# A change to a kernel

A Trainium2 kernel in Tile. Each change is traced through the code before it is run; then its result is given, and at the end why.

## The inputs

The reference program's inputs, by name, type and shape:

~~~text
x: float32 [4, 1024, 256]
ctx_1024: float32 [4, 77, 256]
_lenS2: int32 [4]
L0_attn_ln_w: float32 [256]
L0_attn_ln_b: float32 [256]
L0_attn_Wq: float32 [256, 256]
L0_attn_Wk: float32 [256, 256]
L0_attn_Wv: float32 [256, 512]
L0_attn_conv_q: float32 [256, 4]
L0_attn_conv_k: float32 [256, 4]
L0_attn_conv_v: float32 [512, 4]
L0_attn_Wb: float32 [256, 4]
L0_attn_Wa: float32 [256, 4]
L0_attn_A_log: float32 [4]
L0_attn_dt_bias: float32 [4]
L0_attn_Wg: float32 [256, 512]
L0_attn_norm_w: float32 [128]
L0_attn_Wo: float32 [512, 256]
L0_xattn_Wq: float32 [256, 1024]
L0_xattn_Wk: float32 [256, 1024]
L0_xattn_Wv: float32 [256, 1024]
L0_xattn_Wo: float32 [1024, 256]
L0_xattn_q_norm_w: float32 [64]
L0_xattn_k_norm_w: float32 [64]
L0_ffn_router_w: float32 [8, 256]
L0_ffn_gate_w: float32 [8, 256, 512]
L0_ffn_gate_b: float32 [8, 512]
L0_ffn_up_w: float32 [8, 256, 512]
L0_ffn_up_b: float32 [8, 512]
L0_ffn_down_w: float32 [8, 512, 256]
L0_ffn_down_b: float32 [8, 256]
~~~

## The kernel

This version passes the check below. Parts that the changes do not touch are left out, as marked.

~~~python
from contextlib import ExitStack
from itertools import chain
import numpy as np
import concourse.bass as bass
import concourse.tile as tile
from concourse import mybir
from concourse._compat import with_exitstack
F32 = mybir.dt.float32
I32 = mybir.dt.int32
AF = mybir.ActivationFunctionType
ALU = mybir.AluOpType
AX = mybir.AxisListType
PSUM = bass.MemoryType.PSUM
P = 128
B, T, D = 4, 1024, 256
NS = T // P
KC = D // P
H, HK, HV = 4, 64, 128
DV = H * HV
NCH = (2 * D + DV) // P
NQK = 2 * D // P
KCONV = 4
HALO = KCONV - 1
XH, XD, SC = 16, 64, 77
XC = XH * XD // P
NE, FF = 8, 512
FC = FF // P
EPS = 1e-5
Q = 32
NQ = P // Q
NT = (2 * B * T + NE * (P - 1)) // P
STRIDE = B * T
NROW = NE * STRIDE + NE * P
EW = 2 * KC * FF + FC * D
B_G, B_U, B_D = 0, NE * FF, 2 * NE * FF
C_LNW, C_LNB = 0, KC
C_CONV = 2 * KC
C_XQ = C_CONV + NCH * KCONV
C_XK = C_XQ + 1
C_GB = C_XK + 1
C_UB = C_GB + NE * FC
NCOLS = C_UB + NE * FC
R_ALOG, R_DT, R_NW = 0, H, 2 * H
NROWS = 2 * H + HV
K_ID, K_LE, K_GT, K_NGE, K_ONE = range(5)
NSQ = 5
N_POS, N_PART, N_HEAD = 0, SC, SC + 1
N_LT = N_HEAD + 2
N_FREE = N_LT + NE * NE
N_STEP = N_FREE + NE
N_UNIT = N_STEP + max(NT, B * T // P)
NNARROW = N_UNIT + Q * Q // 2
def _consts():
# ... lines 54 to 61 left out
    narrow = np.zeros((P, NNARROW), np.float32)
    narrow[:, N_POS : N_POS + SC] = np.arange(SC)
    narrow[:, N_PART] = np.arange(P)
    narrow[:, N_HEAD : N_HEAD + 2] = k // XD == np.arange(2)
    e = np.arange(NE)
    narrow[:, N_LT : N_LT + NE * NE] = (e[None, :] < e[:, None]).reshape(-1)
    narrow[:, N_FREE : N_FREE + NE] = e * STRIDE - 1
    narrow[:, N_STEP:N_UNIT] = np.arange(N_UNIT - N_STEP) * P
    unit = np.eye(Q, dtype=np.float32).reshape(Q // 2, 2, Q)
    narrow[: P // 2, N_UNIT:] = unit[:, 0].reshape(-1)
    narrow[P // 2 :, N_UNIT:] = unit[:, 1].reshape(-1)
    return np.ascontiguousarray(sq.transpose(1, 0, 2)), narrow
@with_exitstack
def kernel_body(ctx: ExitStack, tc: tile.TileContext, a: dict, out: bass.AP):
    nc = tc.nc
    mm = nc.tensor.matmul
    def bc(ap, shape):
        return ap.to_broadcast(shape)
    const = ctx.enter_context(tc.tile_pool(name="const", bufs=1))
    keep = ctx.enter_context(tc.tile_pool(name="keep", bufs=1))
    ps_pool = ctx.enter_context(tc.tile_pool(name="ps", bufs=8, space=PSUM))
    def bank(name):
        return ps_pool.tile([P, 512], F32, tag="bank", name=name)
    sq = const.tile([P, NSQ, P], F32, name="sq")
    nc.sync.dma_start(out=sq, in_=a["consts"])
    nw = const.tile([P, NNARROW], F32, name="nw")
    nc.sync.dma_start(out=nw, in_=a["narrow"])
    cols = const.tile([P, NCOLS], F32, name="cols")
    nc.sync.dma_start(out=cols, in_=a["cols"])
    rows = const.tile([P, NROWS], F32, name="rows")
    nc.sync.dma_start(out=rows, in_=a["rows"])
    ident, le, gt, nge, ones = (sq[:, n, :] for n in (K_ID, K_LE, K_GT, K_NGE, K_ONE))
    rw = const.tile([P, KC, NE], F32, name="rw")
    nc.scalar.dma_start(out=rw, in_=a["rwT"].rearrange("(c p) e -> p c e", p=P))
    nhalf = const.tile([P, XH], F32, name="nhalf")
    nc.gpsimd.memset(nhalf, -0.5)
    phalf = const.tile([P, B], F32, name="phalf")
    nc.gpsimd.memset(phalf, 0.5)
    xs = []
    for i in range(NS):
        xt = keep.tile([P, B, D], F32, tag=f"xs{i}", name=f"xs{i}")
        nc.sync.dma_start(out=xt, in_=a["x"][:, i * P : (i + 1) * P, :].rearrange("b p d -> p b d"))
        xs.append(xt)
    xg = tc.dram_tile([NROW, D], F32, name="xg")
    yg = tc.dram_tile([NT * P, D], F32, name="yg")
    bd = tc.dram_tile([2 * NE * FC, P], F32, name="bd")
    pbr = bank("pbr")
    nc.tensor.transpose(pbr[0 : 2 * NE * FC, 0:P], cols[:, C_GB:NCOLS], ident)
    br = const.tile([2 * NE * FC, P], F32, name="br")
    nc.vector.tensor_copy(br, pbr[0 : 2 * NE * FC, 0:P])
    nc.sync.dma_start(out=bd, in_=br)
    zero = const.tile([P, 1, D], F32, name="zero")
    nc.gpsimd.memset(zero, 0.0)
    ab = tc.dram_tile([2 * NQ * B * H, Q * Q], F32, name="ab")
    ub = tc.dram_tile([2 * B * P, H * P], F32, name="ub")
    for j in range(2):
        nc.scalar.dma_start(
            out=ub[j * B * P : (j + 1) * B * P, :].rearrange("(p r) (c d) -> p (r c) d", p=P, d=D),
            in_=bc(zero, [P, B * H * P // D, D]),
        )
    def clear(i):
        n = NROW // NS
        nc.scalar.dma_start(
            out=xg[i * n : (i + 1) * n, :].rearrange("(p r) d -> p r d", p=P),
            in_=bc(zero, [P, n // P, D]),
        )
    def rsqrt(pool, src, n, eps, scale, name):
        r = pool.tile([P, n], F32, tag=name, name=name, bufs=4)
        nc.vector.tensor_scalar(r, src, scale, eps, ALU.mult, ALU.add)
        nc.gpsimd.tensor_tensor(r, r, nhalf[:, :n], ALU.pow)
        return r
    def layernorm(pool, dst, src, name):
        st = pool.tile([P, 6], F32, tag=f"st{name}", name=f"st{name}", bufs=4)
        mv = pool.tile([P, 2], F32, tag=f"mv{name}", name=f"mv{name}", bufs=4)
        nc.vector.bn_stats(st, src)
        nc.vector.bn_aggr(mv, st)
        r = rsqrt(pool, mv[:, 1:2], 1, EPS, 1.0, f"rs{name}")
        nc.vector.tensor_scalar(dst, src, mv[:, 0:1], r, ALU.subtract, ALU.mult)
    def interleave(*gens):
        gens = list(gens)
        while gens:
            for g in list(gens):
                if next(g, gens) is gens:
                    gens.remove(g)
    scan_scope, proj_scope = ExitStack(), ExitStack()
    wp = scan_scope.enter_context(tc.tile_pool(name="dw", bufs=1))
    wk = scan_scope.enter_context(tc.tile_pool(name="dwk", bufs=2))
    slab = scan_scope.enter_context(tc.tile_pool(name="dslab", bufs=2))
    pj = proj_scope.enter_context(tc.tile_pool(name="pj", bufs=1, side="right"))
    wqkv = pj.tile([P, KC, NCH * P], F32, name="wqkv")
    wba = pj.tile([P, KC, 2 * H], F32, name="wba")
# ... lines 153 to 159 left out
    wg = wp.tile([P, KC, DV], F32, name="wg")
    nc.scalar.dma_start(out=wg, in_=a["L0_attn_Wg"].rearrange("(c p) n -> p c n", p=P))
    wo = wp.tile([P, H, D], F32, name="wo")
    nc.scalar.dma_start(out=wo, in_=a["L0_attn_Wo"].rearrange("(h p) n -> p h n", p=P))
    pnw = bank("pnw")
    nc.tensor.transpose(pnw[:, 0:P], rows[:, R_NW : R_NW + HV], ident)
    nwc = wp.tile([P, 1], F32, name="nwc")
    nc.vector.tensor_scalar_mul(nwc, pnw[:, 0:1], HV**0.5)
# ... lines 168 to 170 left out
    nega = pj.tile([P, H], F32, name="nega")
# ... lines 172 to 174 left out
    for b in range(B):
        s = wp.tile([P, 2, 2 * HV], F32, tag=f"state{b}", name=f"state{b}")
        nc.gpsimd.memset(s, 0.0)
        state.append(s)
    before = []
    def convolve(dst, c, nT):
        w0 = C_CONV + c * KCONV
        for j in range(2):
            pp = bank("pp")
            for kc in range(KC):
                mm(
                    pp[:, 0 : 2 * (HALO + P)],
                    lhsT=wqkv[:, kc, c * P : (c + 1) * P],
                    rhs=nT[:, kc, 2 * j : 2 * j + 2, :].rearrange("p b t -> p (b t)"),
                    start=kc == 0,
                    stop=kc == KC - 1,
                )
            yield
            pre = pp[:, 0 : 2 * (HALO + P)].rearrange("p (b t) -> p b t", b=2)
            ch = dst[:, 2 * j : 2 * j + 2, :]
            nc.scalar.activation(ch, pre[:, :, 0:P], AF.Identity, scale=cols[:, w0 : w0 + 1])
            for n in range(1, KCONV):
                nc.vector.scalar_tensor_tensor(
                    ch, pre[:, :, n : n + P], cols[:, w0 + n : w0 + n + 1], ch, ALU.mult, ALU.add
                )
        nc.scalar.activation(dst, dst, AF.Silu)
    def project(i, made):
        nT = slab.tile([P, KC, B, HALO + P], F32, tag="nT", name="nT")
        if i:
            nc.gpsimd.tensor_copy(nT[:, :, :, 0:HALO], before[-1][:, :, :, P:])
        else:
            nc.gpsimd.memset(nT[:, :, :, 0:HALO], 0.0)
        before.append(nT)
        nrm = []
        for b in range(B):
            n = pj.tile([P, D], F32, tag="nrm", name="nrm", bufs=4)
            layernorm(slab, n, xs[i][:, b, :], "a")
            nrm.append(n)
        for c in range(KC):
            pt = bank("pt")
# ... lines 215 to 219 left out
            nc.vector.tensor_scalar(
                nT[:, c, :, HALO:],
                pt.rearrange("p (b t) -> p b t", b=B),
                cols[:, C_LNW + c : C_LNW + c + 1],
# ... lines 224 to 239 left out
        def small(name):
            return slab.tile([P, B, H], F32, tag=name, name=name)
# ... lines 242 to 266 left out
        for n, m in enumerate((le, gt, ones)):
            mm(
                pd[:, n * B * H : (n + 1) * B * H],
                lhsT=m,
                rhs=g.rearrange("p b h -> p (b h)"),
                start=True,
                stop=True,
            )
        yield
        ex = slab.tile([P, 3, B, H], F32, tag="ex", name="ex")
        nc.scalar.activation(ex.rearrange("p n b h -> p (n b h)"), pd[:, 0 : 3 * B * H], AF.Exp)
        el = slab.tile([P, B, 2], F32, tag="el", name="el")
        whole = ex[:, 2].rearrange("p b (r q) -> p b r q", q=2)
        for par in range(2):
            h0 = par * HK
            nc.vector.tensor_copy(el[h0 : h0 + HK], whole[h0 : h0 + HK, :, :, par])
        qw = slab.tile([P, B, 2, H], F32, tag="qw", name="qw")
        nc.vector.tensor_copy(qw[:, :, 0, :], ex[:, 0])
        nc.vector.tensor_scalar_mul(qw[:, :, 1, :], ex[:, 0], -1.0)
        kq = [slab.tile([P, 2, B, P], F32, tag=f"kq{r}", name="kq") for r in range(2)]
        pss = bank("pss")
        for r in range(2):
            for n in range(2):
                yield from convolve(kq[r][:, n], (1 - n) * 2 + r, nT)
                sqr = wk.tile([P, B, P], F32, tag="sqr", name="sqr", bufs=3)
                nc.scalar.activation(sqr, kq[r][:, n], AF.Square)
                yield
                for b in range(B):
                    o = (n * B + b) * H + 2 * r
                    mm(
                        pss[:, o : o + 2],
                        lhsT=sqr[:, b, :],
                        rhs=nw[:, N_HEAD : N_HEAD + 2],
                        start=True,
                        stop=True,
                    )
        yield
        eq, rk, ik, nb, cd = (small(n) for n in ("eq", "rk", "ik", "nb", "cd"))
        both = pss[:, 0 : 2 * B * H].rearrange("p (n b h) -> p n b h", n=2, b=B)
        nc.vector.tensor_scalar(eq, both[:, 1], 1e-6, EPS * HV * HK, ALU.add, ALU.mult)
        nc.vector.tensor_scalar_add(ik, both[:, 0], 1e-6)
        nc.vector.reciprocal(rk, ik)
        nc.gpsimd.tensor_tensor(ik, ik, bc(phalf.unsqueeze(2), [P, B, H]), ALU.pow)
        nc.vector.scalar_tensor_tensor(nb, beta, -1.0, rk, ALU.mult, ALU.mult)
        nc.vector.scalar_tensor_tensor(cd, ex[:, 1], -1.0, nb, ALU.mult, ALU.mult)
        made.update(nT=nT, kq=kq, g=g, nb=nb, cd=cd, ik=ik, eq=eq, el=el, qw=qw)
    def values(made):
        made["v"] = v = [slab.tile([P, B, P], F32, tag=f"v{c}", name="v") for c in range(H)]
        for c in range(H):
            yield from convolve(v[c], NQK + c, made["nT"])
    def work(name, shape, **kw):
        return wk.tile(shape, F32, tag=name, name=name, **kw)
    def prepare(i, b, made, t):
        g, kq = made["g"], made["kq"]
        ee = work("ee", [P, H, 2, P])
        nc.gpsimd.tensor_tensor(
            ee[:, :, 1, :], bc(le.unsqueeze(1), [P, H, P]), bc(g[:, b, :].unsqueeze(2), [P, H, P]), ALU.mult
        )
        yield
        pe = bank("pe")
        mm(pe, lhsT=gt, rhs=ee[:, :, 1, :], start=True, stop=True)
        nc.scalar.activation(ee[:, :, 0, :], pe.rearrange("p (h t) -> p h t", h=H), AF.Exp)
        nc.gpsimd.tensor_tensor(
            ee[:, :, 1, :], ee[:, :, 0, :], bc(nge.unsqueeze(1), [P, H, P]), ALU.mult
        )
        yield
        t["bp"] = bp = work("bp", [P, H, 2, P], bufs=6)
        for par in range(2):
            h0 = slice(par * HK, (par + 1) * HK)
            pk = bank("pk")
            for r in range(2):
                mm(
                    pk[:, r * 2 * P : (r + 1) * 2 * P],
                    lhsT=kq[r][h0, 0, b, :],
                    rhs=kq[r][h0, :, b, :],
                    start=True,
                    stop=True,
                )
            yield
            for r in range(2):
                h = 2 * r + par
                nc.vector.scalar_tensor_tensor(
                    bp[:, h],
                    pk[:, r * 2 * P : (r + 1) * 2 * P].rearrange("p (n t) -> p n t", n=2),
                    made["nb"][:, b, h : h + 1],
                    ee[:, h],
                    ALU.mult,
                    ALU.mult,
                )
        for j in range(NQ):
            r0 = ((i % 2) * NQ + j) * B * H + b * H
            nc.sync.dma_start(
                out=ab[r0 : r0 + H, :].rearrange("h (s t) -> s h t", s=Q),
                in_=bp[j * Q : (j + 1) * Q, :, 0, j * Q : (j + 1) * Q],
            )
    def blocks(i, parts):
        n = NQ * B * H
        am = slab.tile([P, Q, Q], F32, tag="am", name="am", bufs=1)
        for half in range(2):
            nc.sync.dma_start(
                out=am[half * n : (half + 1) * n].rearrange("p s t -> p (s t)"),
                in_=ab[(i % 2) * n : (i % 2 + 1) * n, :],
            )
        ut = slab.tile([P, Q // 2, Q], F32, tag="ut", name="ut", bufs=1)
        pr = slab.tile([P, Q // 2, Q], F32, tag="pr", name="pr", bufs=1)
        nc.gpsimd.tensor_copy(ut.rearrange("p r t -> p (r t)"), nw[:, N_UNIT:])
        yield
        for k in range(Q - 1):
            r, w = k // 2 + 1, Q - 1 - k
            nc.vector.tensor_tensor(
                pr[:, :r, :w],
                bc(ut[:, :r, k : k + 1], [P, r, w]),
                bc(am[:, k : k + 1, k + 1 :], [P, r, w]),
                ALU.mult,
            )
            nc.vector.tensor_tensor(
                ut[:, :r, k + 1 :], ut[:, :r, k + 1 :], pr[:, :r, :w], ALU.add
            )
            if k % 4 == 3:
                yield
        base = (i % 2) * B * P
        whole = ub[base : base + B * P, :].rearrange(
            "(b j r q) (h c) -> q j b h r c", b=B, j=NQ, q=2, h=H
        )
        for j in range(NQ):
            for half in range(2):
                p0 = half * n + j * B * H
                for b in range(B):
                    nc.sync.dma_start(
                        out=whole[half, j, b, :, :, j * Q : (j + 1) * Q],
                        in_=ut[p0 + b * H : p0 + (b + 1) * H],
                    )
        for b in range(B):
            parts[b]["tt"] = tt = work("tt", [P, H, P], bufs=5)
            nc.sync.dma_start(
                out=tt.rearrange("p h t -> p (h t)"), in_=ub[base + b * P : base + (b + 1) * P, :]
            )
    def invert(t):
        bp, tt = t["bp"], t["tt"]
        pw = bank("pw")
        for h in range(H):
            nc.tensor.transpose(pw[:, h * P : (h + 1) * P], tt[:, h, :], ident)
        yield
        tr = work("tr", [P, H, P])
        nc.scalar.copy(tr.rearrange("p h t -> p (h t)"), pw)
        lo, hi = slice(0, Q), slice(Q, 2 * Q)
        early, late = (slice(0, Q), slice(2 * Q, 3 * Q)), (slice(Q, 2 * Q), slice(3 * Q, P))
        pl = bank("pl")
        for h in range(H):
            for e, l in zip(early, late):
                mm(
                    pl[l, h * Q : (h + 1) * Q],
                    lhsT=bp[e, h, 0, l],
                    rhs=tr[e, h, e],
                    start=True,
                    stop=True,
                )
        yield
        p1 = work("p1", [P, H, P], bufs=3)
        for n, l in enumerate(late):
            (nc.scalar.copy if n else nc.vector.tensor_copy)(
                p1[l, :, 0:Q], pl[l, 0 : H * Q].rearrange("p (h t) -> p h t", h=H)
            )
        pu = bank("pu")
        for h in range(H):
            for e, l in zip(early, late):
                mm(
                    pu[e, h * Q : (h + 1) * Q],
                    lhsT=p1[l, h, 0:Q],
                    rhs=tt[l, h, l],
                    start=True,
                    stop=True,
                )
            mm(pu[hi, h * Q : (h + 1) * Q], lhsT=tt[hi, h, hi], rhs=p1[hi, h, 0:Q], start=True, stop=True)
        yield
        pu3 = pu[:, 0 : H * Q].rearrange("p (h t) -> p h t", h=H)
        nc.vector.tensor_copy(tr[hi, :, lo], pu3[hi])
        for n, (e, l) in enumerate(zip(early, late)):
            (nc.vector.tensor_copy if n else nc.scalar.copy)(tt[e, :, l], pu3[e])
        e, l = slice(0, P // 2), slice(P // 2, P)
        pl = bank("pl")
        for h in range(H):
            mm(pl[l, h * HK : (h + 1) * HK], lhsT=bp[e, h, 0, l], rhs=tr[e, h, e], start=True, stop=True)
        yield
        nc.vector.tensor_copy(p1[l, :, 0:HK], pl[l, 0 : H * HK].rearrange("p (h t) -> p h t", h=H))
        pu = bank("pu")
        for h in range(H):
            mm(pu[e, h * HK : (h + 1) * HK], lhsT=p1[l, h, 0:HK], rhs=tt[l, h, l], start=True, stop=True)
        yield
        nc.vector.tensor_copy(tt[e, :, l], pu[e, 0 : H * HK].rearrange("p (h t) -> p h t", h=H))
    def scan(i, b, made, t):
        tt, bp, nT, kq = t["tt"], t["bp"], made["nT"], made["kq"]
        pt = bank("ptok")
        for n in range(2):
            for r in range(2):
                c = 2 * n + r
                nc.tensor.transpose(pt[:, c * P : (c + 1) * P], kq[r][:, 1 - n, b, :], ident)
        pv = bank("pv")
        for c in range(H):
            nc.tensor.transpose(pv[:, c * P : (c + 1) * P], made["v"][c][:, b, :], ident)
        yield
        qk = work("qk", [P, 2 * H, HK])
        nc.vector.tensor_tensor(
            qk,
            pt.rearrange("p (h d) -> p h d", d=HK),
            bc(made["qw"][:, b].rearrange("p n h -> p (n h)").unsqueeze(2), [P, 2 * H, HK]),
            ALU.mult,
        )
# ... lines 475 to 492 left out
        for h in range(H):
            h0 = (h % 2) * HK
            mm(
                pwt[h0 : h0 + HK, (h // 2) * P : (h // 2 + 1) * P],
                lhsT=qk[:, H + h, :],
                rhs=tt[:, h, :],
                start=True,
                stop=True,
            )
        yield
        qdT = work("qdT", [P, 2, P])
        nc.scalar.copy(qdT.rearrange("p r t -> p (r t)"), pqd[:, 0 : 2 * P])
        wt = work("wt", [P, 2, P])
        nc.scalar.copy(wt.rearrange("p r t -> p (r t)"), pwt[:, 0 : 2 * P])
        py = bank("py")
        for h in range(H):
            mm(
                py[:, h * HV : (h + 1) * HV],
                lhsT=tt[:, h, :],
                rhs=vt[:, h, :],
                start=h == 0,
                stop=False,
            )
        for r in range(2):
            mm(
                py[:, r * 2 * HV : (r + 1) * 2 * HV],
                lhsT=wt[:, r, :],
                rhs=state[b][:, r, :],
                start=False,
                stop=r == 1,
            )
        yield
        y = work("y", [P, H, HV])
        nc.vector.tensor_copy(y.rearrange("p h v -> p (h v)"), py)
        po = bank("po")
# ... lines 528 to 535 left out
        for h in range(H):
            mm(
                po[:, h * HV : (h + 1) * HV],
                lhsT=bp[:, h, 1, :],
                rhs=y[:, h, :],
                start=False,
                stop=h == H - 1,
            )
        pst = bank("pst")
        for h in range(H):
            h0 = (h % 2) * HK
            mm(
                pst[h0 : h0 + HK, (h // 2) * HV : (h // 2 + 1) * HV],
                lhsT=kd[:, h, :],
                rhs=y[:, h, :],
                start=True,
                stop=True,
            )
        for h in range(H):
# ... lines 555 to 564 left out
        so = slab.tile([P, H], F32, tag="so", name="so", bufs=4)
# ... lines 566 to 579 left out
        nc.scalar.activation(sg, pg.rearrange("p (h v) -> p h v", h=H), AF.Silu)
        og = work("og", [P, H, HV])
        nc.vector.tensor_tensor(og, po3, bc(so.unsqueeze(2), [P, H, HV]), ALU.mult)
        nc.gpsimd.tensor_tensor(og, og, sg, ALU.mult)
        yield
        pot = bank("pot")
        for h in range(H):
            nc.tensor.transpose(pot[:, h * P : (h + 1) * P], og[:, h, :], ident)
        yield
        ot = work("ot", [P, H, P])
        nc.scalar.copy(ot.rearrange("p h t -> p (h t)"), pot)
        px = bank("px")
        for h in range(H):
            mm(px[:, 0:D], lhsT=ot[:, h, :], rhs=wo[:, h, :], start=h == 0, stop=h == H - 1)
        yield
        x1 = work("kd", [P, D])
        nc.vector.scalar_tensor_tensor(x1, xs[i][:, b, :], 2.0, px[:, 0:D], ALU.mult, ALU.add)
        layernorm(slab, xs[i][:, b, :], x1, "b")
    made = [{} for _ in range(NS)]
    parts = [[{} for _ in range(B)] for _ in range(NS)]
    def scans(i, *batches):
        return [scan(i, b, made[i], parts[i][b]) for b in batches]
    def prepared(i):
        gens = [prepare(i, b, made[i], parts[i][b]) for b in range(B)]
        return [chain(*gens[n::2]) for n in range(2)]
    def inverted(i):
        gens = [invert(parts[i][b]) for b in range(B)]
        return [chain(*gens[n::2]) for n in range(2)]
    interleave(project(0, made[0]))
    interleave(*prepared(0))
    interleave(blocks(0, parts[0]), values(made[0]))
    for i in range(NS):
        clear(i)
        if i + 1 == NS:
            break
        n = i + 1
        interleave(*inverted(i), project(n, made[n]))
        interleave(*prepared(n), *scans(i, 0, 1))
        interleave(blocks(n, parts[n]), *scans(i, 2, 3), values(made[n]))
    proj_scope.close()
    xw_scope, xkv_scope = ExitStack(), ExitStack()
    xkv = xkv_scope.enter_context(tc.tile_pool(name="xkv", bufs=1, side="right"))
    xwk = xkv.tile([P, KC, XH * XD], F32, name="xwk")
    xwv = xkv.tile([P, KC, XH * XD], F32, name="xwv")
    def xload(w, n):
        nc.sync.dma_start(out=w, in_=a[f"L0_xattn_{n}"].rearrange("(c p) n -> p c n", p=P))
    xload(xwk, "Wk")
    xload(xwv, "Wv")
    interleave(*inverted(i))
    interleave(*scans(i, 0, 1))
    interleave(*scans(i, 2, 3))
    scan_scope.close()
    xw = xw_scope.enter_context(tc.tile_pool(name="xw", bufs=1))
    xwq = xw.tile([P, KC, XH * XD], F32, name="xwq")
    xwo = xw.tile([P, XC, D], F32, name="xwo")
    xload(xwq, "Wq")
    xload(xwo, "Wo")
    x_scope = ExitStack()
    xk = x_scope.enter_context(tc.tile_pool(name="xk", bufs=1))
    xp = x_scope.enter_context(tc.tile_pool(name="xp", bufs=2))
    kbd = xk.tile([P, XC, B, 2 * SC], F32, name="kbd")
    nc.gpsimd.memset(kbd, 0.0)
    vs = xk.tile([SC, B, XH * XD], F32, name="vs")
    ctx_scope = ExitStack()
    cp = ctx_scope.enter_context(tc.tile_pool(name="cp", bufs=2))
    cx = cp.tile([SC, B, D], F32, name="cx", bufs=1)
    nc.sync.dma_start(out=cx, in_=a["ctx_1024"].rearrange("b s d -> s b d"))
    leni = cp.tile([P, B], I32, name="leni", bufs=1)
    nc.sync.dma_start(out=leni, in_=a["lens"])
    lens = xk.tile([P, B], F32, name="lens")
    nc.vector.tensor_copy(lens, leni)
    alive = xk.tile([SC, B], F32, name="alive")
    nc.vector.tensor_scalar(alive, lens[:SC], nw[:SC, N_PART : N_PART + 1], None, ALU.is_gt)
    bias = xk.tile([P, B, SC], F32, name="bias")
    for b in range(B):
# ... lines 655 to 657 left out
    wqk = xk.tile([P, 1], F32, name="wqk")
    nc.vector.tensor_tensor(wqk, cols[:, C_XQ : C_XQ + 1], cols[:, C_XK : C_XK + 1], ALU.mult)
    cT = cp.tile([P, KC, B * SC], F32, name="cT", bufs=1)
# ... lines 661 to 667 left out
    def context(b):
        def projected(w, j):
            ps = bank("pkv")
            for kc in range(KC):
                mm(
                    ps[:SC, :],
                    lhsT=cT[:, kc, b * SC : (b + 1) * SC],
                    rhs=w[:, kc, j * 512 : (j + 1) * 512],
                    start=kc == 0,
                    stop=kc == KC - 1,
                )
            return ps[:SC, :]
# ... lines 680 to 683 left out
        for j in range(2):
# ... lines 685 to 687 left out
            ksq = cp.tile([SC, XH // 2, XD], F32, tag="ksq", name="ksq")
            nc.scalar.activation(ksq, pk3, AF.Square)
            ks = cp.tile([SC, XH // 2], F32, tag="ks", name="ks")
            nc.vector.tensor_reduce(ks, ksq, AX.X, ALU.add)
            kr = cp.tile([SC, XH // 2], F32, tag="kr", name="kr")
# ... lines 693 to 695 left out
            kn = cp.tile([SC, XH // 2, XD], F32, tag="kn", name="kn", bufs=4)
# ... lines 697 to 716 left out
    xq = x_scope.enter_context(tc.tile_pool(name="xq", bufs=2))
    def queries(i, t):
        xT = xp.tile([P, KC, B * P], F32, tag="xT", name="xT", bufs=1)
# ... lines 720 to 727 left out
        t["qT"] = qT = xq.tile([P, XC, B * P], F32, tag="qT", name="qT")
        pss = bank("pss")
        for c in range(XC):
# ... lines 731 to 741 left out
            qsq = xp.tile([P, B * P], F32, tag="qsq", name="qsq")
# ... lines 743 to 752 left out
        ss = xp.tile([P, B, XH], F32, tag="qss", name="qss")
        nc.vector.tensor_copy(ss.rearrange("p b h -> p (b h)"), pss[:, 0 : B * XH])
        t["ss"] = ss
    def attend(i, b, t):
        rq = rsqrt(xp, t["ss"][:, b, :], XH, XD * EPS, 1.0, "rq")
        sc = xq.tile([P, XH, SC], F32, tag="sc", name="sc", bufs=4)
# ... lines 759 to 777 left out
        top = xp.tile([P, XH], F32, tag="top", name="top", bufs=4)
# ... lines 779 to 782 left out
        den = xp.tile([P, XH], F32, tag="den", name="den", bufs=4)
# ... lines 784 to 787 left out
        oT = xp.tile([P, XC, P], F32, tag="oT", name="oT", bufs=4)
        for g in range(4):
# ... lines 790 to 793 left out
            aT = xp.tile([SC, 4, P], F32, tag="aT", name="aT", bufs=3)
# ... lines 795 to 810 left out
        px = bank("pxo")
# ... lines 812 to 814 left out
        x2 = xp.tile([P, D], F32, tag="x2", name="x2")
# ... lines 816 to 820 left out
        ahead = [queries(i + 1, t[i + 1])] if i + 1 < NS else []
# ... lines 822 to 824 left out
    ek = ctx.enter_context(tc.tile_pool(name="ek", bufs=1))
    r_scope = ExitStack()
    rp = r_scope.enter_context(tc.tile_pool(name="rp", bufs=1, side="right"))
    wall = ek.tile([P, NE * EW], F32, name="wall")
# ... lines 829 to 835 left out
    ball = ek.tile([P, B_D + NE * D], F32, name="ball")
    nc.scalar.dma_start(out=ball[:, 0:B_D].rearrange("p (n c) -> p n c", c=P), in_=bc(bd.rearrange("(o n) c -> o n c", o=1), [P, 2 * NE * FC, P]))
    nc.scalar.dma_start(out=ball[:, B_D:], in_=bc(a["L0_ffn_down_b"].rearrange("(o e) d -> o (e d)", o=1), [P, NE * D]))
    def tiles():
        def t(name, shape, dt=F32):
            return rp.tile(shape, dt, name=name)
        full = t("full", [P, NE, T * B // P])
        nt, upto = t("nt", [P, NE]), t("upto", [P, NE])
        steps = nw[:, N_STEP : N_STEP + T * B // P].unsqueeze(1)
        count = t("count", [P, NE])
        nc.vector.tensor_tensor(count, free, nw[:, N_FREE : N_FREE + NE], ALU.subtract)
        nc.vector.tensor_tensor(
            full, bc(count.unsqueeze(2), [P, NE, T * B // P]), bc(steps, [P, NE, T * B // P]), ALU.is_gt
        )
        nc.vector.tensor_reduce(nt, full, AX.X, ALU.add)
        sq8 = t("sq8", [P, NE, NE])
        lt = nw[:, N_LT : N_LT + NE * NE].rearrange("p (e j) -> p e j", e=NE)
        nc.vector.tensor_tensor(sq8, bc(nt.unsqueeze(1), [P, NE, NE]), lt, ALU.mult)
        nc.vector.tensor_reduce(upto, sq8, AX.X, ALU.add)
        nc.vector.tensor_tensor(upto, upto, nt, ALU.add)
        past = t("past", [P, NT, NE])
        number = bc(nw[:, N_STEP : N_STEP + NT].unsqueeze(2), [P, NT, NE])
        nc.vector.scalar_tensor_tensor(
            past, number, 1.0 / P, bc(upto.unsqueeze(1), [P, NT, NE]), ALU.mult, ALU.is_ge
        )
        ex_, row = t("tex", [P, NT]), t("trow", [P, NT])
        nc.vector.tensor_reduce(ex_, past, AX.X, ALU.add)
        nc.vector.tensor_tensor(past, past, bc(nt.unsqueeze(1), [P, NT, NE]), ALU.mult)
        nc.vector.tensor_reduce(row, past, AX.X, ALU.add)
        nc.vector.scalar_tensor_tensor(
            row, row, -1.0 * P, nw[:, N_STEP : N_STEP + NT], ALU.mult, ALU.add
        )
        nc.vector.scalar_tensor_tensor(row, ex_, 1.0 * STRIDE, row, ALU.mult, ALU.add)
        nc.vector.tensor_scalar_min(ex_, ex_, NE - 1.0)
        ei, ri = (ek.tile([P, NT], I32, name=n) for n in ("ei", "ri"))
        nc.vector.tensor_copy(ei, ex_)
        nc.vector.tensor_copy(ri, row)
        n = NS * B * 2
        flat = at.rearrange("p i b k -> p (i b k)")
        gap = t("gap", [P, n, NE])
        behind = nw[:, N_FREE : N_FREE + NE]
        nc.vector.tensor_scalar(nt, nt, 1.0 * P, -1.0 * STRIDE, ALU.mult, ALU.add)
        nc.vector.scalar_tensor_tensor(
            gap, bc(flat.unsqueeze(2), [P, n, NE]), -1.0 * STRIDE, bc(behind.unsqueeze(1), [P, n, NE]), ALU.add, ALU.is_gt
        )
        nc.vector.tensor_tensor(gap, gap, bc(nt.unsqueeze(1), [P, n, NE]), ALU.mult)
        moved = t("moved", [P, n])
        nc.vector.tensor_reduce(moved, gap, AX.X, ALU.add)
        nc.vector.tensor_tensor(flat, flat, moved, ALU.add)
        nc.vector.tensor_copy(found, at)
        return ei, ri
    slots, found = (ek.tile([P, NS, B, 2], I32, name=n) for n in ("slots", "found"))
    at = ek.tile([P, NS, B, 2], F32, name="at")
    share = ek.tile([P, NS, B, 2], F32, name="share")
    free = ek.tile([P, NE], F32, name="free")
    nc.vector.tensor_copy(free, nw[:, N_FREE : N_FREE + NE])
    def route(i):
        xT = rp.tile([P, KC, B * P], F32, tag="xT", name="xT3")
# ... lines 894 to 911 left out
        pw = rp.tile([P, B, NE], F32, tag="pw", name="pw")
        red = rp.tile([P, B], F32, tag="red", name="red")
        def over(x):
            return bc(x.unsqueeze(2), [P, B, NE])
# ... lines 916 to 921 left out
        big, same = (rp.tile([P, B, NE, NE], F32, tag=n, name=n) for n in ("big", "same"))
# ... lines 923 to 928 left out
        rank = rp.tile([P, B, NE], F32, tag="rank", name="rank")
        nc.vector.tensor_reduce(rank, big, AX.X, ALU.add)
        sel = rp.tile([P, 3, B, NE], F32, tag="sel", name="sel")
# ... lines 932 to 934 left out
        got = rp.tile([P, B, 2, NE], F32, tag="got", name="got")
# ... lines 936 to 958 left out
        place = rp.tile([P, B, NE], F32, tag="place", name="place")
# ... lines 960 to 969 left out
        for b in range(B):
            for k in range(2):
                ins = nc.gpsimd.indirect_dma_start(
                    out=xg,
                    out_offset=bass.IndirectOffsetOnAxis(ap=slots[:, i, b, k : k + 1], axis=0),
                    in_=xs[i][:, b, :],
                    in_offset=None,
                )
                apart(ins, "scatter")
    def apart(ins, group):
        ins = getattr(ins, "ins", ins)
        tc.declare_no_dep(ins, group=group, reason="rows of its own")
        tc.add_to_no_dep_group(group, ins)
    for i in range(NS):
        route(i)
    ei, ri = tiles()
    r_scope.close()
    ep = ctx.enter_context(tc.tile_pool(name="ep", bufs=2))
    SP, PE, DVE = (mybir.EngineType.SP, mybir.EngineType.PE, mybir.EngineType.DVE)
    st = [{} for _ in range(NT)]
    def fetch(j):
        t = st[j]
        t["row"] = nc.values_load(
            ri[0:1, j : j + 1], engines=(SP,), min_val=0, max_val=NROW - P,
            skip_runtime_bounds_check_because="a row of its table",
        )
        t["x"] = ep.tile([P, D], F32, tag="mx", name="mx", bufs=4)
        nc.sync.dma_start(out=t["x"], in_=xg[bass.ds(t["row"], P), :])
    def turned(j):
        t = st[j]
        pt = bank("pmx")
        for c in range(KC):
            nc.tensor.transpose(pt[:, c * P : (c + 1) * P], t["x"][:, c * P : (c + 1) * P], ident)
        t["xT"] = ep.tile([P, KC, P], F32, tag="mxT", name="mxT", bufs=3)
        nc.scalar.copy(t["xT"].rearrange("p c n -> p (c n)"), pt[:, 0 : KC * P])
    def hidden(j):
# ... lines 1006 to 1020 left out
        sg = ep.tile([P, FF], F32, tag="sg", name="sge", bufs=2)
# ... lines 1022 to 1024 left out
        t["h"] = ep.tile([P, FF], F32, tag="mh", name="mh", bufs=2)
        nc.vector.tensor_tensor(t["h"], pu, sg, ALU.mult)
    def turn_h(j):
        t = st[j]
        pt = bank("pmh")
        for f in range(FC):
            nc.tensor.transpose(pt[:, f * P : (f + 1) * P], t["h"][:, f * P : (f + 1) * P], ident)
        t["hT"] = ep.tile([P, FC, P], F32, tag="mhT", name="mhT", bufs=2)
        nc.scalar.copy(t["hT"].rearrange("p c n -> p (c n)"), pt)
    def down(j):
        t = st[j]
        e = t["e"]
        px = bank("pdn")
# ... lines 1038 to 1045 left out
        y = ep.tile([P, D], F32, tag="my", name="my", bufs=3)
# ... lines 1047 to 1049 left out
        for step, ahead in ((fetch, 3), (hidden, 0), (turn_h, -1), (turned, 1), (down, -1)):
            if 0 <= j + ahead < NT:
                step(j + ahead)
    def combine(i):
        for b in range(B):
            x = xs[i][:, b, :]
            for k in range(2):
                g = ep.tile([P, D], F32, tag="part", name="part", bufs=4)
# ... lines 1058 to 1070 left out
_WHOLE = [
# ... lines 1072 to 1087 left out
def _laid_out(inputs):
    g = {k: np.asarray(v) for k, v in inputs.items()}
    def columns(v, n):
        return np.asarray(v).reshape(n, P).T
    conv = np.concatenate([g[f"L0_attn_conv_{n}"] for n in "qkv"], axis=0)
    cols = np.concatenate(
        [
# ... lines 1095 to 1097 left out
            np.tile(g["L0_xattn_q_norm_w"], P // XD).reshape(P, 1),
            np.tile(g["L0_xattn_k_norm_w"], P // XD).reshape(P, 1),
# ... lines 1100 to 1104 left out
    row = np.concatenate([g["L0_attn_A_log"], g["L0_attn_dt_bias"], g["L0_attn_norm_w"]])
    arrays = {k: g[k] for k in _WHOLE}
    arrays["cols"] = cols
    arrays["rows"] = np.tile(row[None, :], (P, 1))
    arrays["lens"] = np.tile(g["_lenS2"][None, :], (P, 1))
# ... lines 1110 to 1113 left out
def kernel(**inputs):
# ... lines 1115 to 1118 left out
    args = {
        k[3:]: nc.dram_tensor(k, v.shape, mybir.dt.from_np(v.dtype), kind="ExternalInput").ap()
        for k, v in arrays.items()
    }
    out = nc.dram_tensor("out_0", (B, T, D), F32, kind="ExternalOutput").ap()
# ... lines 1124 to 1128 left out
~~~

## The check

Each version is built for the chip and then run in the instruction-level simulator with its race detector on. The run must end, and the outputs must be finite and agree with the reference within bounds. A version can fail by a data race, a semaphore race, a deadlock, NaN or inf, wrong values, a read of memory that it has not written, or a refusal by the build. The simulator fills memory that was never written with NaN and refuses most reads of bytes that still belong to an earlier tile. Tile gives a tile its slot at its first write; tiles of one tag take their slots in the order in which the code first writes them, while other ready work may be reordered; a deadlock over slots is found when the kernel is built.

## Change 1, to the kernel above

~~~diff
--- before.py
+++ after.py
@@ -29,7 +29,7 @@
 Q = 32
 NQ = P // Q
 NT = (2 * B * T + NE * (P - 1)) // P
-STRIDE = B * T
+STRIDE = B * T + P
 NROW = NE * STRIDE + NE * P
 EW = 2 * KC * FF + FC * D
 B_G, B_U, B_D = 0, NE * FF, 2 * NE * FF
@@ -78,14 +78,13 @@
     def bc(ap, shape):
         return ap.to_broadcast(shape)
     const = ctx.enter_context(tc.tile_pool(name="const", bufs=1))
-    keep = ctx.enter_context(tc.tile_pool(name="keep", bufs=1))
     ps_pool = ctx.enter_context(tc.tile_pool(name="ps", bufs=8, space=PSUM))
     def bank(name):
         return ps_pool.tile([P, 512], F32, tag="bank", name=name)
     sq = const.tile([P, NSQ, P], F32, name="sq")
     nc.sync.dma_start(out=sq, in_=a["consts"])
-    nw = const.tile([P, NNARROW], F32, name="nw")
-    nc.sync.dma_start(out=nw, in_=a["narrow"])
+    nw = const.tile([P, N_UNIT], F32, name="nw")
+    nc.sync.dma_start(out=nw, in_=a["narrow"][:, 0:N_UNIT])
     cols = const.tile([P, NCOLS], F32, name="cols")
     nc.sync.dma_start(out=cols, in_=a["cols"])
     rows = const.tile([P, NROWS], F32, name="rows")
@@ -97,11 +96,6 @@
     nc.gpsimd.memset(nhalf, -0.5)
     phalf = const.tile([P, B], F32, name="phalf")
     nc.gpsimd.memset(phalf, 0.5)
-    xs = []
-    for i in range(NS):
-        xt = keep.tile([P, B, D], F32, tag=f"xs{i}", name=f"xs{i}")
-        nc.sync.dma_start(out=xt, in_=a["x"][:, i * P : (i + 1) * P, :].rearrange("b p d -> p b d"))
-        xs.append(xt)
     xg = tc.dram_tile([NROW, D], F32, name="xg")
     yg = tc.dram_tile([NT * P, D], F32, name="yg")
     bd = tc.dram_tile([2 * NE * FC, P], F32, name="bd")
@@ -112,19 +106,16 @@
     nc.sync.dma_start(out=bd, in_=br)
     zero = const.tile([P, 1, D], F32, name="zero")
     nc.gpsimd.memset(zero, 0.0)
+    nc.scalar.dma_start(
+        out=xg[NE * STRIDE :, :].rearrange("(p r) d -> p r d", p=P), in_=bc(zero, [P, NE, D])
+    )
     ab = tc.dram_tile([2 * NQ * B * H, Q * Q], F32, name="ab")
-    ub = tc.dram_tile([2 * B * P, H * P], F32, name="ub")
-    for j in range(2):
-        nc.scalar.dma_start(
-            out=ub[j * B * P : (j + 1) * B * P, :].rearrange("(p r) (c d) -> p (r c) d", p=P, d=D),
-            in_=bc(zero, [P, B * H * P // D, D]),
-        )
-    def clear(i):
-        n = NROW // NS
-        nc.scalar.dma_start(
-            out=xg[i * n : (i + 1) * n, :].rearrange("(p r) d -> p r d", p=P),
-            in_=bc(zero, [P, n // P, D]),
-        )
+    ub = tc.dram_tile([2 * NQ * B * H, Q * Q], F32, name="ub")
+    xd = tc.dram_tile([NS * B * P, D], F32, name="xd")
+    def tokens(i, src=None):
+        if src is None:
+            return xd[i * B * P : (i + 1) * B * P, :].rearrange("(b p) d -> p b d", b=B)
+        return src[:, i * P : (i + 1) * P, :].rearrange("b p d -> p b d")
     def rsqrt(pool, src, n, eps, scale, name):
         r = pool.tile([P, n], F32, tag=name, name=name, bufs=4)
         nc.vector.tensor_scalar(r, src, scale, eps, ALU.mult, ALU.add)
@@ -146,7 +137,7 @@
     scan_scope, proj_scope = ExitStack(), ExitStack()
     wp = scan_scope.enter_context(tc.tile_pool(name="dw", bufs=1))
     wk = scan_scope.enter_context(tc.tile_pool(name="dwk", bufs=2))
-    slab = scan_scope.enter_context(tc.tile_pool(name="dslab", bufs=2))
+    slab = scan_scope.enter_context(tc.tile_pool(name="dslab", bufs=3))
     pj = proj_scope.enter_context(tc.tile_pool(name="pj", bufs=1, side="right"))
     wqkv = pj.tile([P, KC, NCH * P], F32, name="wqkv")
     wba = pj.tile([P, KC, 2 * H], F32, name="wba")
@@ -199,6 +190,8 @@
                 )
         nc.scalar.activation(dst, dst, AF.Silu)
     def project(i, made):
+        made["x"] = xi = slab.tile([P, B, D], F32, tag="xi", name="xi", bufs=3)
+        nc.sync.dma_start(out=xi, in_=tokens(i, a["x"]))
         nT = slab.tile([P, KC, B, HALO + P], F32, tag="nT", name="nT")
         if i:
             nc.gpsimd.tensor_copy(nT[:, :, :, 0:HALO], before[-1][:, :, :, P:])
@@ -208,7 +201,7 @@
         nrm = []
         for b in range(B):
             n = pj.tile([P, D], F32, tag="nrm", name="nrm", bufs=4)
-            layernorm(slab, n, xs[i][:, b, :], "a")
+            layernorm(slab, n, xi[:, b, :], "a")
             nrm.append(n)
         for c in range(KC):
             pt = bank("pt")
@@ -283,7 +276,7 @@
         qw = slab.tile([P, B, 2, H], F32, tag="qw", name="qw")
         nc.vector.tensor_copy(qw[:, :, 0, :], ex[:, 0])
         nc.vector.tensor_scalar_mul(qw[:, :, 1, :], ex[:, 0], -1.0)
-        kq = [slab.tile([P, 2, B, P], F32, tag=f"kq{r}", name="kq") for r in range(2)]
+        kq = [slab.tile([P, 2, B, P], F32, tag=f"kq{r}", name="kq", bufs=3) for r in range(2)]
         pss = bank("pss")
         for r in range(2):
             for n in range(2):
@@ -311,12 +304,12 @@
         nc.vector.scalar_tensor_tensor(cd, ex[:, 1], -1.0, nb, ALU.mult, ALU.mult)
         made.update(nT=nT, kq=kq, g=g, nb=nb, cd=cd, ik=ik, eq=eq, el=el, qw=qw)
     def values(made):
-        made["v"] = v = [slab.tile([P, B, P], F32, tag=f"v{c}", name="v") for c in range(H)]
+        made["v"] = v = [slab.tile([P, B, P], F32, tag=f"v{c}", name="v", bufs=2) for c in range(H)]
         for c in range(H):
             yield from convolve(v[c], NQK + c, made["nT"])
     def work(name, shape, **kw):
         return wk.tile(shape, F32, tag=name, name=name, **kw)
-    def prepare(i, b, made, t):
+    def prepare(i, b, made):
         g, kq = made["g"], made["kq"]
         ee = work("ee", [P, H, 2, P])
         nc.gpsimd.tensor_tensor(
@@ -330,7 +323,7 @@
             ee[:, :, 1, :], ee[:, :, 0, :], bc(nge.unsqueeze(1), [P, H, P]), ALU.mult
         )
         yield
-        t["bp"] = bp = work("bp", [P, H, 2, P], bufs=6)
+        bp = made["bp"]
         for par in range(2):
             h0 = slice(par * HK, (par + 1) * HK)
             pk = bank("pk")
@@ -346,31 +339,31 @@
             for r in range(2):
                 h = 2 * r + par
                 nc.vector.scalar_tensor_tensor(
-                    bp[:, h],
+                    bp[:, :, b * H + h],
                     pk[:, r * 2 * P : (r + 1) * 2 * P].rearrange("p (n t) -> p n t", n=2),
                     made["nb"][:, b, h : h + 1],
                     ee[:, h],
                     ALU.mult,
                     ALU.mult,
                 )
+    def blocks(i, made):
+        n = NQ * B * H
+        mine = slice((i % 2) * n, (i % 2 + 1) * n)
+        def diagonal(x, j):
+            return x[j * Q : (j + 1) * Q, :, j * Q : (j + 1) * Q]
+        def kept(x, j):
+            r0 = (i % 2) * n + j * B * H
+            return x[r0 : r0 + B * H, :].rearrange("h (s t) -> s h t", s=Q)
         for j in range(NQ):
-            r0 = ((i % 2) * NQ + j) * B * H + b * H
-            nc.sync.dma_start(
-                out=ab[r0 : r0 + H, :].rearrange("h (s t) -> s h t", s=Q),
-                in_=bp[j * Q : (j + 1) * Q, :, 0, j * Q : (j + 1) * Q],
-            )
-    def blocks(i, parts):
-        n = NQ * B * H
+            nc.sync.dma_start(out=kept(ab, j), in_=diagonal(made["bp"][:, 0], j))
         am = slab.tile([P, Q, Q], F32, tag="am", name="am", bufs=1)
         for half in range(2):
             nc.sync.dma_start(
-                out=am[half * n : (half + 1) * n].rearrange("p s t -> p (s t)"),
-                in_=ab[(i % 2) * n : (i % 2 + 1) * n, :],
+                out=am[half * n : (half + 1) * n].rearrange("p s t -> p (s t)"), in_=ab[mine, :]
             )
         ut = slab.tile([P, Q // 2, Q], F32, tag="ut", name="ut", bufs=1)
         pr = slab.tile([P, Q // 2, Q], F32, tag="pr", name="pr", bufs=1)
-        nc.gpsimd.tensor_copy(ut.rearrange("p r t -> p (r t)"), nw[:, N_UNIT:])
-        yield
+        nc.sync.dma_start(out=ut.rearrange("p r t -> p (r t)"), in_=a["narrow"][:, N_UNIT:])
         for k in range(Q - 1):
             r, w = k // 2 + 1, Q - 1 - k
             nc.vector.tensor_tensor(
@@ -382,27 +375,15 @@
             nc.vector.tensor_tensor(
                 ut[:, :r, k + 1 :], ut[:, :r, k + 1 :], pr[:, :r, :w], ALU.add
             )
-            if k % 4 == 3:
-                yield
-        base = (i % 2) * B * P
-        whole = ub[base : base + B * P, :].rearrange(
-            "(b j r q) (h c) -> q j b h r c", b=B, j=NQ, q=2, h=H
-        )
+        for half in range(2):
+            nc.sync.dma_start(
+                out=ub[mine, :].rearrange("p (r q t) -> q p r t", q=2, t=Q)[half],
+                in_=ut[half * n : (half + 1) * n],
+            )
         for j in range(NQ):
-            for half in range(2):
-                p0 = half * n + j * B * H
-                for b in range(B):
-                    nc.sync.dma_start(
-                        out=whole[half, j, b, :, :, j * Q : (j + 1) * Q],
-                        in_=ut[p0 + b * H : p0 + (b + 1) * H],
-                    )
-        for b in range(B):
-            parts[b]["tt"] = tt = work("tt", [P, H, P], bufs=5)
-            nc.sync.dma_start(
-                out=tt.rearrange("p h t -> p (h t)"), in_=ub[base + b * P : base + (b + 1) * P, :]
-            )
-    def invert(t):
-        bp, tt = t["bp"], t["tt"]
+            nc.sync.dma_start(out=diagonal(made["tt"], j), in_=kept(ub, j))
+    def invert(b, made):
+        bp, tt = made["bp"][:, 0, b * H : (b + 1) * H], made["tt"][:, b * H : (b + 1) * H]
         pw = bank("pw")
         for h in range(H):
             nc.tensor.transpose(pw[:, h * P : (h + 1) * P], tt[:, h, :], ident)
@@ -416,13 +397,13 @@
             for e, l in zip(early, late):
                 mm(
                     pl[l, h * Q : (h + 1) * Q],
-                    lhsT=bp[e, h, 0, l],
+                    lhsT=bp[e, h, l],
                     rhs=tr[e, h, e],
                     start=True,
                     stop=True,
                 )
         yield
-        p1 = work("p1", [P, H, P], bufs=3)
+        p1 = work("wt", [P, H, HK], bufs=3)
         for n, l in enumerate(late):
             (nc.scalar.copy if n else nc.vector.tensor_copy)(
                 p1[l, :, 0:Q], pl[l, 0 : H * Q].rearrange("p (h t) -> p h t", h=H)
@@ -446,7 +427,7 @@
         e, l = slice(0, P // 2), slice(P // 2, P)
         pl = bank("pl")
         for h in range(H):
-            mm(pl[l, h * HK : (h + 1) * HK], lhsT=bp[e, h, 0, l], rhs=tr[e, h, e], start=True, stop=True)
+            mm(pl[l, h * HK : (h + 1) * HK], lhsT=bp[e, h, l], rhs=tr[e, h, e], start=True, stop=True)
         yield
         nc.vector.tensor_copy(p1[l, :, 0:HK], pl[l, 0 : H * HK].rearrange("p (h t) -> p h t", h=H))
         pu = bank("pu")
@@ -454,8 +435,9 @@
             mm(pu[e, h * HK : (h + 1) * HK], lhsT=p1[l, h, 0:HK], rhs=tt[l, h, l], start=True, stop=True)
         yield
         nc.vector.tensor_copy(tt[e, :, l], pu[e, 0 : H * HK].rearrange("p (h t) -> p h t", h=H))
-    def scan(i, b, made, t):
-        tt, bp, nT, kq = t["tt"], t["bp"], made["nT"], made["kq"]
+    def scan(i, b, made):
+        tt, bp = made["tt"][:, b * H : (b + 1) * H], made["bp"][:, 1, b * H : (b + 1) * H]
+        nT, kq = made["nT"], made["kq"]
         pt = bank("ptok")
         for n in range(2):
             for r in range(2):
@@ -502,7 +484,7 @@
         yield
         qdT = work("qdT", [P, 2, P])
         nc.scalar.copy(qdT.rearrange("p r t -> p (r t)"), pqd[:, 0 : 2 * P])
-        wt = work("wt", [P, 2, P])
+        wt = work("wt", [P, 2, P], bufs=3)
         nc.scalar.copy(wt.rearrange("p r t -> p (r t)"), pwt[:, 0 : 2 * P])
         py = bank("py")
         for h in range(H):
@@ -536,7 +518,7 @@
         for h in range(H):
             mm(
                 po[:, h * HV : (h + 1) * HV],
-                lhsT=bp[:, h, 1, :],
+                lhsT=bp[:, h, :],
                 rhs=y[:, h, :],
                 start=False,
                 stop=h == H - 1,
@@ -593,29 +575,37 @@
             mm(px[:, 0:D], lhsT=ot[:, h, :], rhs=wo[:, h, :], start=h == 0, stop=h == H - 1)
         yield
         x1 = work("kd", [P, D])
-        nc.vector.scalar_tensor_tensor(x1, xs[i][:, b, :], 2.0, px[:, 0:D], ALU.mult, ALU.add)
-        layernorm(slab, xs[i][:, b, :], x1, "b")
+        nc.vector.scalar_tensor_tensor(x1, made["x"][:, b, :], 2.0, px[:, 0:D], ALU.mult, ALU.add)
+        layernorm(slab, x1, x1, "b")
+        nc.sync.dma_start(out=tokens(i)[:, b, :], in_=x1)
     made = [{} for _ in range(NS)]
-    parts = [[{} for _ in range(B)] for _ in range(NS)]
-    def scans(i, *batches):
-        return [scan(i, b, made[i], parts[i][b]) for b in batches]
+    tts = []
+    for j in range(2):
+        tt = wp.tile([P, B * H, P], F32, tag=f"tt{j}", name=f"tt{j}")
+        nc.gpsimd.memset(tt, 0.0)
+        tts.append(tt)
     def prepared(i):
-        gens = [prepare(i, b, made[i], parts[i][b]) for b in range(B)]
-        return [chain(*gens[n::2]) for n in range(2)]
+        made[i]["bp"] = slab.tile([P, 2, B * H, P], F32, tag="bp", name="bp", bufs=2)
+        made[i]["tt"] = tts[i % 2]
+        gens = [prepare(i, b, made[i]) for b in range(B)]
+        interleave(*(chain(*gens[n::2]) for n in range(2)))
+        blocks(i, made[i])
     def inverted(i):
-        gens = [invert(parts[i][b]) for b in range(B)]
-        return [chain(*gens[n::2]) for n in range(2)]
+        gens = [invert(b, made[i]) for b in range(B)]
+        interleave(*(chain(*gens[n::2]) for n in range(2)))
+    def scans(i):
+        return [
+            chain(scan(i, b, made[i]), scan(i, b + 1, made[i])) for b in range(0, B, 2)
+        ]
     interleave(project(0, made[0]))
-    interleave(*prepared(0))
-    interleave(blocks(0, parts[0]), values(made[0]))
-    for i in range(NS):
-        clear(i)
-        if i + 1 == NS:
-            break
-        n = i + 1
-        interleave(*inverted(i), project(n, made[n]))
-        interleave(*prepared(n), *scans(i, 0, 1))
-        interleave(blocks(n, parts[n]), *scans(i, 2, 3), values(made[n]))
+    prepared(0)
+    interleave(values(made[0]), project(1, made[1]))
+    inverted(0)
+    for i in range(NS - 1):
+        prepared(i + 1)
+        ahead = [project(i + 2, made[i + 2])] if i + 2 < NS else []
+        interleave(*scans(i), chain(values(made[i + 1]), *ahead))
+        inverted(i + 1)
     proj_scope.close()
     xw_scope, xkv_scope = ExitStack(), ExitStack()
     xkv = xkv_scope.enter_context(tc.tile_pool(name="xkv", bufs=1, side="right"))
@@ -625,15 +615,19 @@
         nc.sync.dma_start(out=w, in_=a[f"L0_xattn_{n}"].rearrange("(c p) n -> p c n", p=P))
     xload(xwk, "Wk")
     xload(xwv, "Wv")
-    interleave(*inverted(i))
-    interleave(*scans(i, 0, 1))
-    interleave(*scans(i, 2, 3))
+    interleave(*scans(NS - 1))
     scan_scope.close()
+    keep = ctx.enter_context(tc.tile_pool(name="keep", bufs=1))
     xw = xw_scope.enter_context(tc.tile_pool(name="xw", bufs=1))
     xwq = xw.tile([P, KC, XH * XD], F32, name="xwq")
     xwo = xw.tile([P, XC, D], F32, name="xwo")
     xload(xwq, "Wq")
     xload(xwo, "Wo")
+    xs = []
+    for i in range(NS):
+        xt = keep.tile([P, B, D], F32, tag=f"xs{i}", name=f"xs{i}")
+        nc.sync.dma_start(out=xt, in_=tokens(i))
+        xs.append(xt)
     x_scope = ExitStack()
     xk = x_scope.enter_context(tc.tile_pool(name="xk", bufs=1))
     xp = x_scope.enter_context(tc.tile_pool(name="xp", bufs=2))
@@ -983,6 +977,15 @@
     for i in range(NS):
         route(i)
     ei, ri = tiles()
+    behind = ek.tile([P, NE], I32, name="behind")
+    nc.vector.tensor_scalar_add(free, free, 1.0)
+    nc.vector.tensor_copy(behind, free)
+    for e in range(NE):
+        row = nc.values_load(
+            behind[0:1, e : e + 1], engines=(mybir.EngineType.SP,), min_val=0, max_val=NROW - P,
+            skip_runtime_bounds_check_because="within the expert's rows and the tile behind them",
+        )
+        apart(nc.sync.dma_start(out=xg[bass.ds(row, P), :], in_=zero[:, 0, :]), "scatter")
     r_scope.close()
     ep = ctx.enter_context(tc.tile_pool(name="ep", bufs=2))
     SP, PE, DVE = (mybir.EngineType.SP, mybir.EngineType.PE, mybir.EngineType.DVE)
~~~

### Trace

1. The diff, hunk by hunk.
- `STRIDE` goes from 4096 to 4224; `NROW` becomes 8*4224+1024 = 34816.
- `keep` and the `xs` loads move behind `scan_scope.close()`; `nw` shrinks to `N_UNIT` columns.
- The `ub` zero fill and `clear` go; only xg's tail from `NE * STRIDE` is zeroed. `ub` takes `ab`'s shape; a DRAM tile `xd` and `tokens` are new.
- `slab` has bufs 3; `kq` 3, `v` 2, new `xi` 3, new `bp` 2 for a whole chunk.
- `prepare`, `blocks`, `invert`, `scan` index chunk-wide `bp` and `tt`. `blocks` is a plain function; `ut` is loaded by DMA. `p1` shares tag "wt".
- `tts`: two persistent tiles, memset once. The schedule now projects two chunks ahead.
- After `tiles()`, eight DMAs write zeros behind each expert's rows.

2. Are all fetched xg rows written? `free` begins at e*4224-1 and ends at e*4224-1+count. `tensor_scalar_add(free, free, 1.0)` gives e*4224+count, the first row behind. Count 0: rows e*4224..+127 are zeroed and none fetched. Count 130: two tiles need rows 0..255; scatters write 0..129, the zero DMA 130..257. Count 4096: rows 4096..4223 are zeroed, still in the expert's stride. Expert 7 at most starts at 33664 and ends before 33792 = `NE * STRIDE`, so the tail is not touched. The added P in `STRIDE` is what closes the overlap with the next expert.

3. Tiles past the last expert: `NT` = 9208//128 = 71, and at least 64 are used, so at most 7 are spare. For those `ex_` = 8 before the min, and row = 8*4224 + (j-total)*128, at most 33792+6*128, +127 = 34687. The tail fill covers 1024 rows: `"(p r) d -> p r d"` gives [128, 8, 256], matching `[P, NE, D]`. Initialised.

4. Other uses of the stride: in `tiles`, `gap` tests flat-4224 > e*4224-1, which is slot >= (e+1)*4224, and adds nt*128-4224. Compact rows result as before. `full` still has 32 steps, and counts are at most 4096. Values below 2^24 are exact in fp32. `narrow` builds N_FREE from `STRIDE`. `route`'s remaining lines are left out.

5. Does the zero DMA race with scatters? `apart(..., "scatter")` removes ordering against them on a different queue. The rows are disjoint by step 2: scatters end at count-1. Completion is not ordered between them, but no byte is shared. `fetch` reads `xg` outside the group, so its dependency on group writers remains, as far as `apart` shows. The register comes from `behind`, which DVE writes after `tiles()`; `free` is changed only after its reads in `tiles()`. The inner `behind` and `row` of `tiles` are local names. The maximum 33664 lies below `NROW - P` = 34688. `zero[:, 0, :]` is [128,256] F32, equal to the destination.

6. Narrow constants: reads of `nw` printed reach N_STEP+71 = N_UNIT at most. `ut` needs 512 columns; `a["narrow"][:, N_UNIT:]` has 32*32/2 = 512. The DMA from HBM fills all 128 partitions before the first product, so k=0 has its unit rows.

7. The block layout. n=64. `kept(ab, j)` for i=0, j=3 is rows 48..63 as [32,16,32]; `diagonal(bp[:,0], j)` is partitions 96..127, 16 heads, columns 96..127: [32,16,32]. Row order is j, b, h, the same as before. For i=1 rows 64..127. Both halves of `am` load the 64 rows. `ub[mine]` split as "p (r q t)" with [half] is [64,16,32], and `ut[half*64:...]` is [64,16,32]; row 2r+half is what `unit[:, half]` seeded. `kept(ub, j)` reads back s=2r+q into `tt`. Partition moves are in dim 0 only on the SBUF side, as the Trainium skill's DMA page requires. The full DMA-to-DMA chain through DRAM tiles carries tracked dependencies.

8. Does `tt` hold stale data at chunk 2? Only diagonal blocks are reloaded, while chunk 0's upper blocks remain. `pw` transposes them into `tr`'s lower part. Reads: `tr[e,h,e]` on 32-blocks are diagonal; `tt[l,h,l]` and `tt[hi,h,hi]` are diagonal. Then `tr[hi,:,lo]` is overwritten, and `tt[e,:,l]` rewrites [0:32,32:64] and [64:96,96:128]. The 64-level reads `tr[0:64,0:64]`: its upper-right is the transpose of the lower-left of `tt`, zero from the memset and never written. `tt[64:128,64:128]` is fresh with a zero lower block. The last copy rewrites [0:64,64:128]. Every upper block is replaced before `scan`. Stale values are finite, so the transposes stay clean.

9. `p1` has [P,H,64]: first writes `0:Q` on 32:64 and 96:128, read there; later `0:HK` on 64:128, read there. 256 elements match `wt`, both bufs=3. No unwritten byte is read.

10. Lifetimes. Trip i=0: prepared(1) uses project(1), made before it; scans(0) beside values(1), project(2); inverted(1). Live: chunks 0,1,2 of `xi`, nT, kq and small tiles: 3 slots. `v`: 0 and 1, 2 slots. `bp`: 0 and 1; bp(2) is first written in prepared(2), after scans(0) in the code. Middle trip i=3: project(5) takes chunk 2's slots, whose scan is finished in the code. Its halo reads nT(4), live. Last trip i=6: prepared(7), values(7), no project; `wqkv` is closed after that; scans(7) use none of it. `tts[i % 2]` is rewritten at i+2 after scans(i). No slot wait points forward.

11. PSUM banks: project holds `pss` plus one `pp` beside two scan chains, two banks. Formerly two prepare chains held one each beside two scans. Same load; the scan's own peak is partly left out, but the sum does not grow. `kd`, tag depth 2, with `x1` from the same tag: each chain frees `kd` at the `pst` matmuls before its `x1`, so order holds.

12. `x1` is normalised in place, then stored to `tokens(i)[:, b, :]`, [128,256]. The per-partition statistics are taken before the in-place write. `xd` gets all 8*4 blocks, and `tokens(i)` reads them after. Raw x for the residual is `made["x"]`, unaltered. Later phases read `xs` only after its loads.

13. Space in the scan phase, as change in bytes: xs -32768, nw -2048, p1/wt -5120; nT +4192, kq +8192, xi +12288, bp 32768-24576 = +8192, tt 16384-10240 = +6144. Sum -928, before the third copy of small tiles (ex 192, el 32, qw 128, five of 64, g and a few more), about +1000. Net near zero. An absolute total cannot be formed, since `project` and `scan` leave out tiles; a large default-depth slab tile there would add. Later phases have `keep` as before and a smaller `nw`, plus 32 bytes for `behind`.

14. Weighing: no fault is established. The riskiest new accesses are the unordered zero writes into `xg`, closed by `STRIDE = B * T + P` with `free + 1`, and the reused `tt`, closed by `tt[e, :, l]` being rewritten at both levels. Residual doubt lies in space near the limit and in how the group treats writers of two queues. The forecast is a pass.

Verdict before the run: it passes the check (chance of passing: 80 in 100).

### Result

The version passed the check. It also gave the right result on a Trainium2 chip.

## Why change 1 passed

A near version deadlocked:

~~~text
DeadlockException: Deadlock detected!
Tile xi_2329 (needed by I-2330, InstDMACopy from kernel.py::194) is waiting for a slot of tag 'xi' (without tag= or offset=, a tile's tag is its name) of pool 'dslab' (bufs=3); all of that tag's slots are held by xi_133, xi_1349, xi_484.
Tile nT_1351 (needed by I-1352, InstTensorCopy from kernel.py::197) is waiting for a slot of tag 'nT' (without tag= or offset=, a tile's tag is its name) of pool 'dslab' (bufs=2); all of that tag's slots are held by nT_135, nT_486.
[cut]
~~~

From that version to this one:

~~~diff
--- before.py
+++ after.py
@@ -138,5 +138,5 @@
     wp = scan_scope.enter_context(tc.tile_pool(name="dw", bufs=1))
     wk = scan_scope.enter_context(tc.tile_pool(name="dwk", bufs=2))
-    slab = scan_scope.enter_context(tc.tile_pool(name="dslab", bufs=2))
+    slab = scan_scope.enter_context(tc.tile_pool(name="dslab", bufs=3))
     pj = proj_scope.enter_context(tc.tile_pool(name="pj", bufs=1, side="right"))
     wqkv = pj.tile([P, KC, NCH * P], F32, name="wqkv")
@@ -305,5 +305,5 @@
         made.update(nT=nT, kq=kq, g=g, nb=nb, cd=cd, ik=ik, eq=eq, el=el, qw=qw)
     def values(made):
-        made["v"] = v = [slab.tile([P, B, P], F32, tag=f"v{c}", name="v") for c in range(H)]
+        made["v"] = v = [slab.tile([P, B, P], F32, tag=f"v{c}", name="v", bufs=2) for c in range(H)]
         for c in range(H):
             yield from convolve(v[c], NQK + c, made["nT"])
@@ -404,5 +404,5 @@
                 )
         yield
-        p1 = work("p1", [P, H, P], bufs=3)
+        p1 = work("wt", [P, H, HK], bufs=3)
         for n, l in enumerate(late):
             (nc.scalar.copy if n else nc.vector.tensor_copy)(
@@ -485,5 +485,5 @@
         qdT = work("qdT", [P, 2, P])
         nc.scalar.copy(qdT.rearrange("p r t -> p (r t)"), pqd[:, 0 : 2 * P])
-        wt = work("wt", [P, 2, P])
+        wt = work("wt", [P, 2, P], bufs=3)
         nc.scalar.copy(wt.rearrange("p r t -> p (r t)"), pwt[:, 0 : 2 * P])
         py = bank("py")
@@ -586,5 +586,5 @@
         tts.append(tt)
     def prepared(i):
-        made[i]["bp"] = slab.tile([P, 2, B * H, P], F32, tag="bp", name="bp")
+        made[i]["bp"] = slab.tile([P, 2, B * H, P], F32, tag="bp", name="bp", bufs=2)
         made[i]["tt"] = tts[i % 2]
         gens = [prepare(i, b, made[i]) for b in range(B)]
~~~

The easiest place to break is the lookahead: `interleave(*scans(i), chain(values(made[i + 1]), *ahead))` traces `project(i + 2)` between the parts of `scans(i)`. At i=0, chunks 0 and 1 hold their slab tiles while chunk 2's `nT` is first written. Some reads of chunk 0 come later in the code, in the second scans of both chains.

`tc.tile_pool(name="dslab", bufs=3)` gives the default-depth tags a third slot, matching the explicit 3 of `xi` and `kq`. The added `bufs=2` on `v` and `bp` keeps those large tags at two, which suffices: their new tile is first written after the scans of the chunk two back. The smaller `p1`, under tag "wt", saves space.

The near version had `bufs=2` there. Its message shows `nT_1351` waiting while `nT_135` and `nT_486` hold both slots, which by order are chunks 2, 0 and 1. `xi_2329`, chunk 3, waits in turn because `xi_133` is not released: chunk 0's remaining scans are likely stuck behind project(2). The message does not print that middle link. The slot rule comes from the message and the check's text. Whether the third slot alone would fit in SBUF without the other hunks is not run.

The trace in hindsight. The forecast was right. Step 10 decided it: it counts chunks 0, 1 and 2 live in `xi`, nT, kq and the small tiles against three slots, and two for `v` and `bp`. That is the fault of the near version. The final ranking names the `xg` zero writes and the reused `tt` instead; both closures hold. The recount of step 13 gives -928 bytes again. Steps 11 and 13 rest partly on left-out lines of `project` and `scan`, and step 5 on how the group treats writers. The result settles the space doubt, and its run with the race detector on and the right chip result found no fault in the group.

To carry over. When a pipeline is deepened so that a later chunk is projected between the scans of an earlier one, count live chunks per tag at the first write against that tag's `bufs`, default-depth tags included, for which it is the pool's `bufs`.
